# A change to a kernel

A Trainium2 kernel in raw Bass. Each change is traced through the code before it is run; then its result is given, and at the end why.

## The inputs

The reference program's inputs, by name, type and shape:

~~~text
L0_attn_x: float32 [2, 2048, 256]
L0_attn_Wq: float32 [256, 256]
L0_attn_bq: float32 [256]
L0_attn_Wk: float32 [256, 256]
L0_attn_bk: float32 [256]
L0_attn_Wv: float32 [256, 256]
L0_attn_bv: float32 [256]
L0_attn_Wo: float32 [256, 256]
L0_attn_bo: float32 [256]
L0_ffn_w_g: float32 [256, 8]
L0_ffn_c_fc: float32 [8, 256, 1024]
L0_ffn_c_proj: float32 [8, 1024, 256]
L0_c: float32 [2, 256]
L0_wmod: float32 [256, 1536]
~~~

## The kernel

This version passes the check below. Parts that the changes do not touch are left out, as marked.

~~~python
from contextlib import ExitStack
import numpy as np
import concourse.bass as bass
from concourse import mybir
B, T, D = 2, 2048, 256
N = B * T
H, DH = 16, 16
BH = B * H
NE, HID = 8, 1024
P = 128
TT = N // P
KC = D // P
CAP = int(2 * 1.25 * N / NE)
CAP += CAP % 2
SLOTS = NE * CAP
BLK = 256
NB = CAP // BLK
assert NB * BLK == CAP
TRASH = SLOTS + BLK
XROWS = TRASH + 2 * N
EPS = 1e-5
QT = 8
UQ = QT * P
NKT = T // P
VW = 32
KS = 6 * DH
PRO = 65
ROUTER_AT = 33000
PU = 33
def adaln_block(nc, x, wqk, bqk, wv, bv, wo, bo, wg, cfc, cproj, c, wmod, trig, consts, out):
    f32, bf16, i32, f32r = mybir.dt.float32, mybir.dt.bfloat16, mybir.dt.int32, mybir.dt.float32r
    ALU, ACT, AX = mybir.AluOpType, mybir.ActivationFunctionType, mybir.AxisListType
    qs = nc.dram_tensor("q_parts", [BH, 3 * DH, T], bf16, kind="Internal").ap()
    ks = nc.dram_tensor("k_parts", [BH, 3 * DH, T], bf16, kind="Internal").ap()
    os_ = nc.dram_tensor("o_heads", [2, BH, DH + 1, T], f32, kind="Internal").ap()
    linv = nc.dram_tensor("inv_sums", [BH, T], f32, kind="Internal").ap()
    xe = nc.dram_tensor("x_slots", [XROWS, D], f32, kind="Internal").ap()
    ye = nc.dram_tensor("y_slots", [SLOTS, D], f32, kind="Internal").ap()
    ctx = ExitStack()
    with ctx:
        def sb(name, shape, dt=f32, stack=ctx):
            return stack.enter_context(nc.sbuf_tensor(name, shape, dt))
        def sem(name):
            return ctx.enter_context(nc.semaphore(name))
        xs = sb("xs", [P, TT, D])
        cst = sb("cst", [P, 336])
        ident, tri = cst[:, 0:128], cst[:, 128:256]
        iota_m8 = cst[:, 256:264]
        trash_id = cst[:, 272:336]
        identb = sb("identb", [P, P], bf16)
        bc = sb("bc", [P, 4, B, D])
        GA, GB, CB, SB = range(4)
        bob = sb("bob", [P, D])
        wo_s = sb("wo_s", [P, KC, D])
        wg_s = sb("wg_s", [P, KC, NE])
        bv_s = sb("bv_s", [P, KC])
        modc = sb("modc", [P, 4, KC, B])
        stats = sb("stats", [P, TT, 6])
        mv = sb("mv", [P, TT, 2])
        std = sb("std", [P, TT])
        rstd = sb("rstd", [P, TT])
        lg = sb("lg", [P, TT, NE])
        pw = sb("pw", [P, 2, TT])
        idx = sb("idx", [P, 2, 2, TT], i32)
# ... lines 65 to 98 left out
        h2 = sb("h2", [P, TT, D], stack=epi)
        h2T = sb("h2T", [P, 2, KC, P], stack=epi)
        wog = sb("wog", [P, KC, D], stack=epi)
        gbo = sb("gbo", [P, D], stack=epi)
# ... lines 103 to 108 left out
        stg = sb("stg", [P, 2, HID * KC], stack=moe)
        w1p = [sb(f"w1{c_}", [P, 2, KC, HID], f32r, moe) for c_ in "hl"]
        w2p = [sb(f"w2{c_}", [P, 2, HID // P, D], f32r, moe) for c_ in "hl"]
# ... lines 112 to 117 left out
        ga_ = sb("gath", [P, 4, 2, D], stack=moe)
        moe.close()
        rt = ExitStack()
        sb("hold", [P, ROUTER_AT], stack=rt)
        oh = sb("oh", [P, 2, TT, NE], stack=rt)
        lw = sb("lw", [P, TT, NE], stack=rt)
        lw2 = sb("lw2", [P, TT, NE], stack=rt)
        sel = sb("sel", [P, TT, NE], stack=rt)
        m12 = sb("m12", [P, 4, TT], stack=rt)
        pf = sb("pf", [P, 2, 64, NE], stack=rt)
        rk = sb("rk", [P, 4, 2, TT], stack=rt)
        onesm = sb("onesm", [P, P], stack=rt)
        rt.close()
        ps = ctx.enter_context(nc.psum_tensor("ps", [P, 8, 512], f32))
        bank = [ps[:, b, :] for b in range(8)]
        names = """c_in w_in x_in0 x_in1 x_in2 x_in3 zero_set zero_out v_one
            sil_exp sil_rep modc_mm bc_mm mod_done dch pch ach std_in std_out xn_done xT_mm hT_done
            qk_mm qk_used v_mm v_used r_done hi_done mid_in mid_done lo_in lo_done parts_out0 parts_out1 idb
            mxld0 mxld1 exld0 exld1 item mxfree nm_done nmp_done shift0 shift1
            vst_done st_mm p_done pv_mm o_done oout0 oout1
            bo_mm bo_done wo_in l_in l_rec l_out lb_in cx_in cx_pool cx_dve wog_set xb_set h2_set wo_mm x1_done xn2_done
            h2T_mm h2T_done lg_mm lg_out
            ex_in ex_done oh_done cum_mm idx_done slots_in wt_in wt_hi wt_done xr_in0 xr_in1 tx_mm xT_hi xT_sb
            fc_mm hh_done ht_done hl_done pj_mm y_done y_out0 y_out1 g_in0 g_in1 g_in2 g_in3 comb out_done""".split()
        S = {n: sem(n) for n in names}
        block = ctx.enter_context(nc.Block())
# ... lines 144 to 148 left out
        def v1(i, a, c_):
            return i * a + c_
        NBODY = BH // 2
        SPLIT = NBODY // B
        TB = TT // B
        ZN = TRASH // P * D // 512
        GOES = ((0, H), (H, 2 * H - 2), (2 * H - 2, 2 * H))
        def chunks(go):
            h0, h1 = GOES[go]
            return [(c % KC, max(h0, 8 * c), min(h1, 8 * c + 8)) for c in range(h0 // 8, (h1 + 7) // 8)]
        FETCHED = [sum(len(chunks(j)) for j in range(go + 1)) for go in range(3)]
        @block.sync
        def _(sp):
# ... lines 162 to 168 left out
            def load_x(q):
                sp.dma_start(xs[:, 8 * q:8 * q + 8, :], xv[:, 8 * q:8 * q + 8, :]).then_inc(S[f"x_in{q}"], 16)
# ... lines 171 to 209 left out
            def body(i, last):
                for n in range(2):
                    head = i * 2 + n
                    final = last and n == 1
                    if not last:
                        sp.wait_ge(S["item"], v1(i, 4 * PU, PRO + 2 * PU * n))
                        load_stacks(qmx, kmx, n, i * 2 + (n + 2), S[f"mxld{n}"])
                    if not final:
                        if n or not isinstance(i, int):
                            sp.wait_ge(S["st_mm"], v1(i, 64, 32 * n))
                        load_stacks(qex, kex, 1 - n, i * 2 + (n + 1), S[f"exld{1 - n}"])
                    shift(n, 1, turned(i, 2 * n + 1))
                    for half in range(2):
                        sp.wait_ge(S["o_done"], v1(i, 4, 2 * n + half + 1))
                        for g in range(4):
                            q0 = UQ * half + 512 * (g % 2)
                            sp.dma_start(os_[g // 2, head, :, q0:q0 + 512],
                                         osb[32 * g:32 * g + DH + 1, :]).then_inc(S[f"oout{half}"], 16)
                        if half == 0 and not final:
                            shift(1 - n, 0, turned(i, 2 * n + 2))
            with sp.Fori(0, NBODY - 1) as i:
                body(i, False)
            body(NBODY - 1, True)
            sp.wait_ge(S["slots_in"], 2 * TT * 16)
            def load_rows_at(par, blk):
                sp.dma_start(xr[:, par], xe.rearrange("(g t p) d -> g p t d", p=P, t=2)[blk]) \
                    .then_inc(S[f"xr_in{par}"], 16)
# ... lines 237 to 258 left out
        def _(dve):
            V = nc.vector
            chain = [0]
            def link(ins):
                chain[0] += 1
                ins.then_inc(S["dch"], 1)
                dve.wait_ge(S["dch"], chain[0])
# ... lines 266 to 308 left out
            V.tensor_copy(rep[:, :, 0, :], bv_s[:].unsqueeze(2).broadcast_to([P, KC, P])).then_inc(S["bo_done"], 1)
            dve.wait_ge(S["bo_mm"], 1)
            V.tensor_tensor(bob[:], bank[5][:, 0:D], bob[:], ALU.add).then_inc(S["bo_done"], 1)
# ... lines 312 to 391 left out
            def batch_end(b):
                n0, n1 = TB * b, TB * b + TB
                dve.wait_ge(S["xb_set"], b + 1)
                for t in range(n0, n1 + 1):
                    if t < n1:
                        dve.wait_ge(S["wo_mm"], t + 1)
                        V.tensor_tensor(xs[:, t, :], bank[4 + t % 2][:, 0:D], xs[:, t, :], ALU.add) \
                            .then_inc(S["x1_done"], 1)
                    if t > n0:
                        dve.wait_ge(S["x1_done"], t)
                        last = V.bn_stats(stats[:, t - 1, :], xs[:, t - 1, :])
                link(last)
                for t in range(n0, n1):
                    last = V.bn_aggr(mv[:, t, :], stats[:, t, :])
                link(last)
                norm_std(3 + b, n0, n1)
                for t in range(n0, n1):
                    V.tensor_scalar(h2[:, t, :], xs[:, t, :], mv[:, t, 0:1], rstd[:, t:t + 1],
                                    ALU.subtract, ALU.mult).then_inc(S["xn2_done"], 1)
                dve.wait_ge(S["lg_mm"], TB * b + TB)
                V.tensor_copy(lg[:, TB * b:TB * b + TB, :],
                              bank[6][:, 0:TB * NE].rearrange("p (t e) -> p t e", e=NE)).then_inc(S["lg_out"], 1)
            with dve.Fori(0, SPLIT) as i:
                att_body(i, False)
            att_body(SPLIT, False)
            batch_end(0)
            with dve.Fori(SPLIT + 1, NBODY - 1) as i:
                att_body(i, False)
            att_body(NBODY - 1, True)
            inv_sums(2)
            dve.wait_ge(S["lb_in"], 32 * FETCHED[2])
            c_, h0, _ = chunks(2)[0]
            rows = slice(DH * (h0 % 8), P)
            V.tensor_tensor(cxT[rows, c_, :], cxT[rows, c_, :], lT[rows, c_, :], ALU.mult).then_inc(S["cx_dve"], 1)
            batch_end(1)
            dve.wait_ge(S["lg_out"], B)
            link(V.memset(onesm[:], 1.0))
            def over_e(a):
                return a.unsqueeze(2).broadcast_to([P, TT, NE])
            def over_t(a):
                return a.unsqueeze(1).broadcast_to([P, TT, NE])
            def pick(k, src):
                link(V.tensor_reduce(m12[:, k, :], src, AX.X, ALU.max))
                link(V.tensor_tensor(lw2[:], src, over_e(m12[:, k, :]), ALU.is_equal))
                link(V.tensor_tensor(lw2[:], lw2[:], over_t(iota_m8), ALU.mult))
                link(V.tensor_reduce(rk[:, 0, k, :], lw2[:], AX.X, ALU.min))
                link(V.tensor_tensor(oh[:, k], over_t(iota_m8), over_e(rk[:, 0, k, :]), ALU.is_equal))
            pick(0, lg[:])
            link(V.scalar_tensor_tensor(lw[:].rearrange("p t e -> p (t e)"), oh[:, 0].rearrange("p t e -> p (t e)"),
                                        -3.0e38, lg[:].rearrange("p t e -> p (t e)"), ALU.mult, ALU.add))
            pick(1, lw[:])
            V.tensor_tensor(sel[:], oh[:, 0], oh[:, 1], ALU.add).then_inc(S["oh_done"], 1)
            dve.wait_ge(S["oh_done"], 1)
            link(V.tensor_tensor(lw[:], lg[:], sel[:], ALU.mult))
            link(V.tensor_scalar(lw2[:], sel[:], -1.0, 1.0e9, ALU.add, ALU.mult))
            link(V.tensor_tensor(lw[:], lw[:], lw2[:], ALU.add))
            link(V.tensor_reduce(m12[:, 2, :], lw[:], AX.X, ALU.max))
            V.tensor_tensor(lw2[:], lw[:], over_e(m12[:, 2, :]), ALU.subtract).then_inc(S["ex_in"], 1)
            dve.wait_ge(S["ex_done"], 1)
            link(V.tensor_reduce(m12[:, 2, :], lw[:], AX.X, ALU.add))
            link(V.reciprocal(m12[:, 3, :], m12[:, 2, :]))
            for k in range(2):
                link(V.tensor_tensor(lw2[:], lw[:], oh[:, k], ALU.mult))
                link(V.tensor_reduce(rk[:, 1, k, :], lw2[:], AX.X, ALU.add))
                link(V.tensor_tensor(pw[:, k, :], rk[:, 1, k, :], m12[:, 3, :], ALU.mult))
            dve.wait_ge(S["cum_mm"], 2)
            tot = bank[6].rearrange("p (t e) -> p t e", e=NE)
            link(V.memset(pf[:, 0, 0:1, :], 0.0))
            link(V.tensor_copy(pf[:, 0, 1:64, :], tot[:, 0:63, :]))
            cur = 0
            for s in (1, 2, 4, 8, 16, 32):
                link(V.tensor_copy(pf[:, 1 - cur, 0:s, :], pf[:, cur, 0:s, :]))
                link(V.tensor_tensor(pf[:, 1 - cur, s:64, :], pf[:, cur, s:64, :], pf[:, cur, 0:64 - s, :], ALU.add))
                cur = 1 - cur
            link(V.tensor_tensor(pf[:, cur], pf[:, cur], bank[5].rearrange("p (t e) -> p t e", e=NE), ALU.add))
            for k in range(2):
                link(V.tensor_tensor(lw[:], pf[:, cur, 32 * k:32 * k + 32, :], oh[:, k], ALU.mult))
                link(V.tensor_reduce(rk[:, 1, k, :], lw[:], AX.X, ALU.add))
            link(V.tensor_scalar(rk[:, 2], rk[:, 1], float(CAP), None, ALU.is_lt))
            link(V.tensor_scalar(rk[:, 0], rk[:, 0], 8.0, float(CAP), ALU.add, ALU.mult))
            link(V.tensor_tensor(rk[:, 0], rk[:, 0], rk[:, 1], ALU.add))
            link(V.tensor_tensor(pw[:], pw[:], rk[:, 2], ALU.mult))
            link(V.tensor_tensor(rk[:, 3], rk[:, 0], rk[:, 2], ALU.mult))
            link(V.tensor_copy(idx[:, 1], rk[:, 3]))
            tid = trash_id.rearrange("p (k t) -> p k t", k=2)
            link(V.tensor_tensor(rk[:, 1], rk[:, 0], tid, ALU.subtract))
            link(V.tensor_tensor(rk[:, 1], rk[:, 1], rk[:, 2], ALU.mult))
            link(V.tensor_tensor(rk[:, 1], rk[:, 1], tid, ALU.add))
            V.tensor_copy(idx[:, 0], rk[:, 1]).then_inc(S["idx_done"], 1)
            def low_parts(i, n):
                for hf in range(2):
                    dve.wait_ge(S["ht_done"], v1(i, 4 * NB, 2 * n + hf + 1))
# ... lines 484 to 486 left out
            def xt_out(i, n):
                dve.wait_ge(S["tx_mm"], v1(i, 2 * NB, n + 1))
                if not (isinstance(i, int) and i * 2 * NB + n < 2):
                    dve.wait_ge(S["fc_mm"], v1(i, 4 * NB, 2 * (n - 1)))
                src = bank[6 + n % 2].rearrange("p (k s) -> p k s", k=KC)
                V.tensor_copy(xTp[0][:, n % 2], src).then_inc(S["xT_hi"], 1)
# ... lines 493 to 521 left out
        def _(act):
            A = nc.scalar
# ... lines 524 to 572 left out
            def exp_step(i, c_):
                act.wait_ge(S["st_mm"], v1(i, 64, c_ + 1))
                if not (isinstance(i, int) and i == 0 and c_ < 4):
                    act.wait_ge(S["pv_mm"], v1(i, 32, c_ // 2 - 1))
                s = c_ % 2
                A.activation(pr[:, c_ % 4, :], ps[:, 2 * s:2 * s + 2, :].rearrange("p a n -> p (a n)"), ACT.Exp,
                             scale=0.25).then_inc(S["p_done"], 1)
            def att_body(i, last, split=False):
                for u in range(4):
                    for k in range(NKT):
                        if not ((last or split) and u == 3 and k >= NKT - 2):
                            exp_step(i, NKT * u + k + 2)
                    act.wait_ge(S["pv_mm"], v1(i, 32, NKT // 2 * (u + 1)))
                    if isinstance(i, int) and i == 0 and u == 0:
                        act.wait_ge(S["zero_out"], 16 * ZN)
                    else:
                        act.wait_ge(S[f"oout{(u + 1) % 2}"], v1(i, 128, 64 * ((u + 1) // 2)))
                    A.activation(osb[:], bank[7], ACT.Copy).then_inc(S["o_done"], 1)
            def batch_end(b):
                n0 = TB * b
                act.wait_ge(S["std_in"], 3 + b)
                A.activation(std[:, n0:n0 + TB], std[:, n0:n0 + TB], ACT.Sqrt).then_inc(S["std_out"], 1)
                for t in range(n0, n0 + TB):
                    act.wait_ge(S["h2T_mm"], t + 1)
                    if t >= 2:
                        act.wait_ge(S["lg_mm"], t - 1)
                    for k in range(KC):
                        A.activation(h2T[:, t % 2, k, :], bank[4 + t % 2][:, P * k:P * k + P], ACT.Identity,
                                     scale=modc[:, 3, k, b:b + 1], bias=modc[:, 2, k, b:b + 1]) \
                            .then_inc(S["h2T_done"], 1)
            exp_step(0, 0)
            exp_step(0, 1)
            att_body(0, False)
# ... lines 606 to 612 left out
                att_body(i, False)
            att_body(NBODY - 1, True)
            batch_end(1)
            act.wait_ge(S["ex_in"], 1)
            A.activation(lw[:], lw2[:], ACT.Exp).then_inc(S["ex_done"], 1)
            def gelu(i, n):
                for hf in range(2):
                    act.wait_ge(S["fc_mm"], v1(i, 4 * NB, 2 * n + hf + 1))
                    if hf == 0 and not (isinstance(i, int) and i * 2 * NB + n < 2):
                        act.wait_ge(S["pj_mm"], v1(i, 4 * NB, 2 * (n - 1)))
                    src = ps[:, 2 * hf:2 * hf + 2, :].rearrange("p a n -> p (a n)")
                    A.activation(hdp[0][:, n % 2, 4 * hf:4 * hf + 4, :].rearrange("p m s -> p (m s)"), src,
# ... lines 625 to 635 left out
        def _(pool):
            G = nc.gpsimd
# ... lines 638 to 659 left out
            def att_body(i, last):
                for n in range(2):
                    if not (last and n == 1):
                        if not (isinstance(i, int) and i == 0 and n == 0):
                            pool.wait_ge(S["pv_mm"], v1(i, 32, 16 * n))
                        stage_values(i, 1 - n, i * 2 + (n + 1))
                    for half in range(2):
                        if (not last or n == 0) and not (isinstance(i, int) and i == SPLIT and n + half == 2):
                            split_max(i, 2 * n + half + 3, half)
                        if isinstance(i, int) and i == SPLIT:
                            if n == 0 and half == 0:
                                load_sums(0)
                            elif n == 0:
                                load_outputs(0)
                            else:
                                normalise(0, n - 1 + half)
                        if last:
                            if n == 0 and half == 0:
                                load_sums(1)
                            elif n == 0:
                                load_outputs(1)
                            else:
                                normalise(1, n - 1 + half)
            def load_sums(go):
                h0, h1 = GOES[go]
                for half in range(2):
                    pool.wait_ge(S[f"oout{half}"], h1 * 4 * 16)
                for half in range(2):
                    if half:
                        pool.wait_ge(S["l_in"], 32 * go + 16)
                    pool.dma_start(ls[0:8 * (h1 - h0), :], os_[half, h0:h1, DH, :],
                                   accum_op=ALU.add if half else ALU.bypass).then_inc(S["l_in"], 16)
            def load_outputs(go):
                h0, h1 = GOES[go]
                if go < 2:
                    pool.wait_ge(S["bo_done"], 2)
                    if go:
                        pool.wait_ge(S["wo_mm"], TB)
                    for k in range(KC):
                        G.tensor_tensor(wog[:, k, :], wo_s[:, k, :], bc[:, GA, go], ALU.mult).then_inc(S["wog_set"], 1)
                    G.tensor_tensor(gbo[:], bob[:], bc[:, GA, go], ALU.mult).then_inc(S["wog_set"], 1)
                    pool.wait_ge(S["wog_set"], 3 * go + 3)
                    tiles = xs[:, TB * go:TB * go + TB, :]
                    G.tensor_tensor(tiles, tiles, gbo[:].unsqueeze(1).broadcast_to([P, TB, D]), ALU.add) \
                        .then_inc(S["xb_set"], 1)
                pool.wait_ge(S["l_rec"], go + 1)
                pool.dma_start(linv[h0:h1, :], ls[0:8 * (h1 - h0), :]).then_inc(S["l_out"], 16)
                pool.wait_ge(S["l_out"], 16 * (go + 1))
                for k, a, b in chunks(go):
                    rows = slice(DH * (a % 8), DH * (a % 8) + DH * (b - a))
                    pool.dma_start(cxT[rows, k, :], os_[0, a:b, 0:DH, :]).then_inc(S["cx_in"], 16)
                pool.wait_ge(S["cx_in"], 16 * FETCHED[go])
                for k, a, b in chunks(go):
                    rows = slice(DH * (a % 8), DH * (a % 8) + DH * (b - a))
                    pool.dma_start(cxT[rows, k, :], os_[1, a:b, 0:DH, :], accum_op=ALU.add).then_inc(S["lb_in"], 16)
                    pool.dma_start(lT[rows, k, :], linv[a:b, :].unsqueeze(1).broadcast_to([b - a, DH, T])) \
                        .then_inc(S["lb_in"], 16)
# ... lines 717 to 735 left out
            w2v = cproj.rearrange("e (k p) n -> e p k n", p=P)
            def load_weights(e):
                if e:
                    pool.wait_ge(S["wt_done"], 2 * e)
                pool.dma_start(stg[:, 0, :].rearrange("p (k n) -> p k n", k=KC), w1v[e]).then_inc(S["wt_in"], 16)
                pool.dma_start(stg[:, 1, :].rearrange("p (k n) -> p k n", n=D), w2v[e]).then_inc(S["wt_in"], 16)
            def split_weights(e):
                pool.wait_ge(S["wt_in"], 32 * (e + 1))
                if e >= 2:
                    pool.wait_ge(S["pj_mm"], 2 * NB * (e - 1))
                for j, w in enumerate((w1p, w2p)):
                    hi, lo = (w[c_][:, e % 2].rearrange("p k n -> p (k n)") for c_ in range(2))
                    G.tensor_copy(hi, stg[:, j, :]).then_inc(S["wt_hi"], 1)
                    pool.wait_ge(S["wt_hi"], 2 * e + j + 1)
                    G.tensor_tensor(lo, stg[:, j, :], hi.bitcast(f32), ALU.subtract).then_inc(S["wt_done"], 1)
            att_body(0, False)
            with pool.Fori(1, SPLIT) as i:
                att_body(i, False)
            att_body(SPLIT, False)
# ... lines 755 to 760 left out
            load_outputs(2)
            pool.wait_ge(S["o_done"], 2 * BH)
            load_weights(0)
            h_rows(1)
            split_weights(0)
            load_weights(1)
            split_weights(1)
            pool.wait_ge(S["idx_done"], 1)
            pool.wait_ge(S["zero_out"], 16 * ZN)
            pool.wait_ge(S["h2_set"], 8)
            for t in range(TT):
                for k in range(2):
                    pool.indirect_dma_start(out=xe, out_offset=bass.IndirectOffsetOnAxis(ap=idx[:, 0, k, t:t + 1], axis=0),
                                            in_=h2[:, t, :], in_offset=None).then_inc(S["slots_in"], 16)
            for e in range(2, NE):
                load_weights(e)
                split_weights(e)
            for par in range(2):
                pool.wait_ge(S[f"y_out{par}"], NE * NB // 2 * 16)
            for t in range(TT):
                if t >= 4:
# ... lines 782 to 787 left out
        def _(pe):
            M = nc.tensor.matmul
# ... lines 790 to 846 left out
            def scoresT(i, c_):
                n, half, k = c_ // 32 % 2, c_ // NKT % 2, c_ % NKT
                if not (isinstance(i, int) and i == 0 and c_ < 2):
                    pe.wait_ge(S["p_done"], v1(i, 64, c_ - 1))
                s = c_ % 2
                for j in range(2):
                    q0 = UQ * half + 512 * j
                    m = M(bank[2 * s + j], kex[:, n, P * k:P * k + P], qex[:, n, q0:q0 + 512], start=True, stop=True)
                m.then_inc(S["st_mm"], 1)
# ... lines 856 to 882 left out
            pe.wait_ge(S["v_used"], 32)
            scoresT(0, 0)
            scoresT(0, 1)
            def att_body(i, last):
                for u in range(4):
                    n, half = u // 2, u % 2
                    quiet = last and u >= 2
                    base = PRO + PU * u
                    for k in range(0, NKT, 2):
                        c_ = NKT * u + k
                        def maxima(m):
                            if not quiet:
                                score(i, 1 - n, base + m + (m >= 10), QT * half + m // 4, m % 4, True)
                        if not quiet and k == 0 and half == 0:
                            pe.wait_ge(S[f"mxld{1 - n}"], v1(i, 96, 96 * (n + 1)))
                        more = not (last and c_ == 62)
                        if more:
                            if k == NKT - 2:
                                unit_ready(i, c_ + 2)
                            scoresT(i, c_ + 2)
                        maxima(2 * k)
                        maxima(2 * k + 1)
                        if k == 4 and not (last and u == 3):
                            turn(i, base + (0 if quiet else 10), (u + 1) % 2, u + 2)
                        if more:
                            scoresT(i, c_ + 3)
                        maxima(2 * k + 2)
                        weigh(i, c_)
                        maxima(2 * k + 3)
            def logits(t):
                pe.wait_ge(S["h2T_done"], 2 * (t + 1))
                for k in range(KC):
                    m = M(bank[6][:, NE * (t % TB):NE * (t % TB) + NE], h2T[:, t % 2, k, :], wg_s[:, k, :],
                          start=(k == 0), stop=(k == KC - 1))
                m.then_inc(S["lg_mm"], 1)
            def batch_end(b):
                n0 = TB * b
                items = PRO + PU * 4 * (SPLIT + 1) if b == 0 else PRO + PU * (2 * BH - 2) + 1
                pe.wait_ge(S["mxfree"], items)
                pe.wait_ge(S["cx_pool"], 8 * b + 8)
                if b:
                    pe.wait_ge(S["cx_dve"], 1)
                pe.wait_ge(S["xb_set"], b + 1)
                for t in range(n0, n0 + TB):
                    if t >= n0 + 2:
                        pe.wait_ge(S["x1_done"], t - 1)
                    for k in range(KC):
                        m = M(bank[4 + t % 2][:, 0:D], cxT[:, k, P * (t - n0):P * (t - n0) + P], wog[:, k, :],
                              start=(k == 0), stop=(k == KC - 1))
                    m.then_inc(S["wo_mm"], 1)
                for t in range(n0, n0 + TB):
                    pe.wait_ge(S["xn2_done"], t + 1)
                    pe.wait_ge(*((S["h2T_done"], 2 * (t - 1)) if t >= n0 + 2 else (S["x1_done"], n0 + TB)))
                    for k in range(KC):
                        m = nc.tensor.transpose(bank[4 + t % 2][:, P * k:P * k + P], h2[:, t, P * k:P * k + P],
                                                ident)
                    m.then_inc(S["h2T_mm"], 1)
                    if t > n0:
                        logits(t - 1)
                logits(n0 + TB - 1)
                pe.wait_ge(S["lg_out"], b + 1)
# ... lines 944 to 949 left out
                att_body(i, False)
            att_body(NBODY - 1, True)
            batch_end(1)
            pe.wait_ge(S["oh_done"], 1)
            ohf = oh[:].rearrange("p k t e -> p (k t e)")
            M(bank[5], tri, ohf, start=True, stop=True).then_inc(S["cum_mm"], 1)
            M(bank[6], onesm[:], ohf, start=True, stop=True).then_inc(S["cum_mm"], 1)
            def turn_rows(i, n):
                pe.wait_ge(S[f"xr_in{n % 2}"], v1(i, 16 * NB, 16 * (n // 2 + 1)))
                if not (isinstance(i, int) and i * 2 * NB + n < 2):
                    pe.wait_ge(S["xT_sb"], v1(i, 2 * NB, n - 1))
                for k in range(KC):
                    for t in range(2):
                        m = nc.tensor.transpose(bank[6 + n % 2][:, BLK * k + P * t:BLK * k + P * t + P],
                                                xr[:, n % 2, t, P * k:P * k + P], ident)
                m.then_inc(S["tx_mm"], 1)
            pe.wait_ge(S["idx_done"], 1)
            turn_rows(0, 0)
            PAIRS = ((0, 0), (0, 1), (1, 0))
            def moe_body(i, last):
# ... lines 970 to 1005 left out
_ORDER = ["x", "wqk", "bqk", "wv", "bv", "wo", "bo", "wg", "cfc", "cproj", "c", "wmod", "trig", "consts"]
def kernel(L0_attn_x, L0_attn_Wq, L0_attn_bq, L0_attn_Wk, L0_attn_bk, L0_attn_Wv, L0_attn_bv, L0_attn_Wo,
# ... lines 1008 to 1015 left out
    ang = np.tile((np.arange(T, dtype=np.float32)[:, None] * inv[None]).T, (H, 1))
# ... lines 1017 to 1033 left out
    args = [nc.dram_tensor(k, arrays[k].shape, mybir.dt.from_np(arrays[k].dtype), kind="ExternalInput").ap()
            for k in _ORDER]
    out = nc.dram_tensor("out", (B, T, D), mybir.dt.float32, kind="ExternalOutput").ap()
# ... lines 1037 to 1040 left out
~~~

## The check

Each version is built for the chip and then run in the instruction-level simulator with its race detector on. The run must end, and the outputs must be finite and agree with the reference within bounds. A version can fail by a data race, a semaphore race, a deadlock, NaN or inf, wrong values, a read of memory that it has not written, or a refusal by the build. The simulator fills memory that was never written with NaN and refuses most reads of bytes that still belong to an earlier tile.

## Change 1, to the kernel above

~~~diff
--- before.py
+++ after.py
@@ -25,7 +25,6 @@
 VW = 32
 KS = 6 * DH
 PRO = 65
-ROUTER_AT = 33000
 PU = 33
 def adaln_block(nc, x, wqk, bqk, wv, bv, wo, bo, wg, cfc, cproj, c, wmod, trig, consts, out):
     f32, bf16, i32, f32r = mybir.dt.float32, mybir.dt.bfloat16, mybir.dt.int32, mybir.dt.float32r
@@ -118,14 +117,17 @@
         ga_ = sb("gath", [P, 4, 2, D], stack=moe)
         moe.close()
         rt = ExitStack()
-        sb("hold", [P, ROUTER_AT], stack=rt)
-        oh = sb("oh", [P, 2, TT, NE], stack=rt)
-        lw = sb("lw", [P, TT, NE], stack=rt)
-        lw2 = sb("lw2", [P, TT, NE], stack=rt)
-        sel = sb("sel", [P, TT, NE], stack=rt)
-        m12 = sb("m12", [P, 4, TT], stack=rt)
-        pf = sb("pf", [P, 2, 64, NE], stack=rt)
-        rk = sb("rk", [P, 4, 2, TT], stack=rt)
+        sb("hold", [P, BH * NKT * (DH + 1)], stack=rt)
+        oh = sb("oh", [P, B, 2, TT // B, NE], stack=rt)
+        lw = sb("lw", [P, B, TT // B, NE], stack=rt)
+        lw2 = sb("lw2", [P, B, TT // B, NE], stack=rt)
+        sel = sb("sel", [P, B, TT // B, NE], stack=rt)
+        m12 = sb("m12", [P, 2, B, TT // B], stack=rt)
+        rk = sb("rk", [P, 6, 2, TT // B], stack=rt)
+        lim = sb("lim", [P, TT // B], stack=rt)
+        pf = sb("pf", [P, 2, 2, TT // B + 1, NE], stack=rt)
+        base = sb("base", [P, 2, NE], stack=rt)
+        first0 = sb("first0", [P, NE], stack=rt)
         onesm = sb("onesm", [P, P], stack=rt)
         rt.close()
         ps = ctx.enter_context(nc.psum_tensor("ps", [P, 8, 512], f32))
@@ -136,7 +138,7 @@
             mxld0 mxld1 exld0 exld1 item mxfree nm_done nmp_done shift0 shift1
             vst_done st_mm p_done pv_mm o_done oout0 oout1
             bo_mm bo_done wo_in l_in l_rec l_out lb_in cx_in cx_pool cx_dve wog_set xb_set h2_set wo_mm x1_done xn2_done
-            h2T_mm h2T_done lg_mm lg_out
+            h2T_mm h2T_act h2T_dve lg_mm lg_out
             ex_in ex_done oh_done cum_mm idx_done slots_in wt_in wt_hi wt_done xr_in0 xr_in1 tx_mm xT_hi xT_sb
             fc_mm hh_done ht_done hl_done pj_mm y_done y_out0 y_out1 g_in0 g_in1 g_in2 g_in3 comb out_done""".split()
         S = {n: sem(n) for n in names}
@@ -230,6 +232,11 @@
             with sp.Fori(0, NBODY - 1) as i:
                 body(i, False)
             body(NBODY - 1, True)
+            w1v = cfc.rearrange("e (k p) n -> e p k n", p=P)
+            w2v = cproj.rearrange("e (k p) n -> e p k n", p=P)
+            sp.wait_ge(S["wt_done"], 2)
+            sp.dma_start(stg[:, 0, :].rearrange("p (k n) -> p k n", k=KC), w1v[1]).then_inc(S["wt_in"], 16)
+            sp.dma_start(stg[:, 1, :].rearrange("p (k n) -> p k n", n=D), w2v[1]).then_inc(S["wt_in"], 16)
             sp.wait_ge(S["slots_in"], 2 * TT * 16)
             def load_rows_at(par, blk):
                 sp.dma_start(xr[:, par], xe.rearrange("(g t p) d -> g p t d", p=P, t=2)[blk]) \
@@ -405,9 +412,17 @@
                     last = V.bn_aggr(mv[:, t, :], stats[:, t, :])
                 link(last)
                 norm_std(3 + b, n0, n1)
-                for t in range(n0, n1):
-                    V.tensor_scalar(h2[:, t, :], xs[:, t, :], mv[:, t, 0:1], rstd[:, t:t + 1],
-                                    ALU.subtract, ALU.mult).then_inc(S["xn2_done"], 1)
+                for t in range(n0, n1 + 2):
+                    if t < n1:
+                        V.tensor_scalar(h2[:, t, :], xs[:, t, :], mv[:, t, 0:1], rstd[:, t:t + 1],
+                                        ALU.subtract, ALU.mult).then_inc(S["xn2_done"], 1)
+                    if t >= n0 + 2:
+                        u = t - 2
+                        dve.wait_ge(S["h2T_mm"], u + 1)
+                        if u >= 2:
+                            dve.wait_ge(S["lg_mm"], u - 1)
+                        V.tensor_scalar(h2T[:, u % 2, 1, :], bank[4 + u % 2][:, P:2 * P], modc[:, 3, 1, b:b + 1],
+                                        modc[:, 2, 1, b:b + 1], ALU.mult, ALU.add).then_inc(S["h2T_dve"], 1)
                 dve.wait_ge(S["lg_mm"], TB * b + TB)
                 V.tensor_copy(lg[:, TB * b:TB * b + TB, :],
                               bank[6][:, 0:TB * NE].rearrange("p (t e) -> p t e", e=NE)).then_inc(S["lg_out"], 1)
@@ -418,6 +433,62 @@
             with dve.Fori(SPLIT + 1, NBODY - 1) as i:
                 att_body(i, False)
             att_body(NBODY - 1, True)
+            V.memset(onesm[:], 1.0)
+            V.memset(base[:], 0.0)
+            def over_e(a):
+                shape = list(a.shape) + [NE]
+                return a.unsqueeze(len(a.shape)).broadcast_to(shape)
+            def over_t(a):
+                return a.unsqueeze(1).broadcast_to([P, TB, NE])
+            def pick(b, k, src):
+                link(V.tensor_reduce(m12[:, 0, b], src, AX.X, ALU.max))
+                link(V.tensor_tensor(lw2[:, b], src, over_e(m12[:, 0, b]), ALU.is_equal))
+                link(V.tensor_tensor(lw2[:, b], lw2[:, b], over_t(iota_m8), ALU.mult))
+                link(V.tensor_reduce(rk[:, 0, k, :], lw2[:, b], AX.X, ALU.min))
+                return V.tensor_tensor(oh[:, b, k], over_t(iota_m8), over_e(rk[:, 0, k, :]), ALU.is_equal)
+            def flat(a):
+                return a.rearrange("p t e -> p (t e)")
+            def place(b):
+                logit = lg[:, TB * b:TB * b + TB, :]
+                link(pick(b, 0, logit))
+                link(V.scalar_tensor_tensor(flat(lw[:, b]), flat(oh[:, b, 0]), -3.0e38, flat(logit),
+                                            ALU.mult, ALU.add))
+                pick(b, 1, lw[:, b]).then_inc(S["oh_done"], 1)
+                link(V.tensor_copy(pf[:, 0, :, 0, :], base[:]))
+                dve.wait_ge(S["cum_mm"], b + 1)
+                cum, tot = (bank[5][:, 256 * j:256 * j + 256].rearrange("p (k t e) -> p k t e", k=2, e=NE)
+                            for j in range(2))
+                link(V.tensor_copy(pf[:, 0, :, 1:TB + 1, :], tot))
+                cur = 0
+                for n in (1, 2, 4, 8, 16):
+                    a_, b_ = pf[:, cur], pf[:, 1 - cur]
+                    V.tensor_copy(b_[:, :, 0:n, :], a_[:, :, 0:n, :])
+                    link(V.tensor_tensor(b_[:, :, n:, :], a_[:, :, n:, :], a_[:, :, 0:TB + 1 - n, :], ALU.add))
+                    cur = 1 - cur
+                V.tensor_copy(base[:], pf[:, cur, :, TB, :])
+                link(V.tensor_tensor(pf[:, cur, :, 0:TB, :], pf[:, cur, :, 0:TB, :], cum, ALU.add))
+                V.tensor_tensor(lw2[:, b], oh[:, b, 1], over_t(base[:, 0]), ALU.mult)
+                link(V.tensor_tensor(pf[:, cur, :, 0:TB, :], pf[:, cur, :, 0:TB, :], oh[:, b], ALU.mult))
+                V.tensor_reduce(rk[:, 2, 1, :], lw2[:, b], AX.X, ALU.add)
+                link(V.tensor_reduce(rk[:, 1], pf[:, cur, :, 0:TB, :], AX.X, ALU.add))
+                V.tensor_copy(rk[:, 2, 0, :], rk[:, 1, 0, :])
+                V.tensor_scalar(rk[:, 3, 0, :], rk[:, 1, 0, :], 0.0, None, ALU.add)
+                V.tensor_scalar(rk[:, 3, 1, :], rk[:, 1, 1, :], -1.0, float(CAP - 1), ALU.mult, ALU.add)
+                V.tensor_scalar(rk[:, 0], rk[:, 0], 8.0, float(CAP), ALU.add, ALU.mult)
+                link(V.tensor_tensor(rk[:, 2, 1, :], rk[:, 2, 1, :], rk[:, 1, 1, :], ALU.add))
+                V.tensor_scalar(rk[:, 4], rk[:, 2], float(CAP), None, ALU.is_lt)
+                link(V.tensor_tensor(rk[:, 0], rk[:, 0], rk[:, 3], ALU.add))
+                tid = trash_id.rearrange("p (k t) -> p k t", k=2)[:, :, TB * b:TB * b + TB]
+                V.tensor_tensor(rk[:, 3], rk[:, 0], rk[:, 4], ALU.mult)
+                link(V.tensor_tensor(rk[:, 1], rk[:, 0], tid, ALU.subtract))
+                V.tensor_copy(idx[:, 1, :, TB * b:TB * b + TB], rk[:, 3])
+                link(V.tensor_tensor(rk[:, 1], rk[:, 1], rk[:, 4], ALU.mult))
+                link(V.tensor_tensor(rk[:, 1], rk[:, 1], tid, ALU.add))
+                V.tensor_copy(idx[:, 0, :, TB * b:TB * b + TB], rk[:, 1]).then_inc(S["idx_done"], 1)
+                if b == 0:
+                    V.tensor_copy(lim[:], rk[:, 2, 1, :])
+                link(V.tensor_copy(pw[:, :, TB * b:TB * b + TB], rk[:, 4]))
+            place(0)
             inv_sums(2)
             dve.wait_ge(S["lb_in"], 32 * FETCHED[2])
             c_, h0, _ = chunks(2)[0]
@@ -425,59 +496,36 @@
             V.tensor_tensor(cxT[rows, c_, :], cxT[rows, c_, :], lT[rows, c_, :], ALU.mult).then_inc(S["cx_dve"], 1)
             batch_end(1)
             dve.wait_ge(S["lg_out"], B)
-            link(V.memset(onesm[:], 1.0))
-            def over_e(a):
-                return a.unsqueeze(2).broadcast_to([P, TT, NE])
-            def over_t(a):
-                return a.unsqueeze(1).broadcast_to([P, TT, NE])
-            def pick(k, src):
-                link(V.tensor_reduce(m12[:, k, :], src, AX.X, ALU.max))
-                link(V.tensor_tensor(lw2[:], src, over_e(m12[:, k, :]), ALU.is_equal))
-                link(V.tensor_tensor(lw2[:], lw2[:], over_t(iota_m8), ALU.mult))
-                link(V.tensor_reduce(rk[:, 0, k, :], lw2[:], AX.X, ALU.min))
-                link(V.tensor_tensor(oh[:, k], over_t(iota_m8), over_e(rk[:, 0, k, :]), ALU.is_equal))
-            pick(0, lg[:])
-            link(V.scalar_tensor_tensor(lw[:].rearrange("p t e -> p (t e)"), oh[:, 0].rearrange("p t e -> p (t e)"),
-                                        -3.0e38, lg[:].rearrange("p t e -> p (t e)"), ALU.mult, ALU.add))
-            pick(1, lw[:])
-            V.tensor_tensor(sel[:], oh[:, 0], oh[:, 1], ALU.add).then_inc(S["oh_done"], 1)
-            dve.wait_ge(S["oh_done"], 1)
-            link(V.tensor_tensor(lw[:], lg[:], sel[:], ALU.mult))
-            link(V.tensor_scalar(lw2[:], sel[:], -1.0, 1.0e9, ALU.add, ALU.mult))
-            link(V.tensor_tensor(lw[:], lw[:], lw2[:], ALU.add))
-            link(V.tensor_reduce(m12[:, 2, :], lw[:], AX.X, ALU.max))
-            V.tensor_tensor(lw2[:], lw[:], over_e(m12[:, 2, :]), ALU.subtract).then_inc(S["ex_in"], 1)
-            dve.wait_ge(S["ex_done"], 1)
-            link(V.tensor_reduce(m12[:, 2, :], lw[:], AX.X, ALU.add))
-            link(V.reciprocal(m12[:, 3, :], m12[:, 2, :]))
-            for k in range(2):
-                link(V.tensor_tensor(lw2[:], lw[:], oh[:, k], ALU.mult))
-                link(V.tensor_reduce(rk[:, 1, k, :], lw2[:], AX.X, ALU.add))
-                link(V.tensor_tensor(pw[:, k, :], rk[:, 1, k, :], m12[:, 3, :], ALU.mult))
-            dve.wait_ge(S["cum_mm"], 2)
-            tot = bank[6].rearrange("p (t e) -> p t e", e=NE)
-            link(V.memset(pf[:, 0, 0:1, :], 0.0))
-            link(V.tensor_copy(pf[:, 0, 1:64, :], tot[:, 0:63, :]))
-            cur = 0
-            for s in (1, 2, 4, 8, 16, 32):
-                link(V.tensor_copy(pf[:, 1 - cur, 0:s, :], pf[:, cur, 0:s, :]))
-                link(V.tensor_tensor(pf[:, 1 - cur, s:64, :], pf[:, cur, s:64, :], pf[:, cur, 0:64 - s, :], ALU.add))
-                cur = 1 - cur
-            link(V.tensor_tensor(pf[:, cur], pf[:, cur], bank[5].rearrange("p (t e) -> p t e", e=NE), ALU.add))
-            for k in range(2):
-                link(V.tensor_tensor(lw[:], pf[:, cur, 32 * k:32 * k + 32, :], oh[:, k], ALU.mult))
-                link(V.tensor_reduce(rk[:, 1, k, :], lw[:], AX.X, ALU.add))
-            link(V.tensor_scalar(rk[:, 2], rk[:, 1], float(CAP), None, ALU.is_lt))
-            link(V.tensor_scalar(rk[:, 0], rk[:, 0], 8.0, float(CAP), ALU.add, ALU.mult))
-            link(V.tensor_tensor(rk[:, 0], rk[:, 0], rk[:, 1], ALU.add))
-            link(V.tensor_tensor(pw[:], pw[:], rk[:, 2], ALU.mult))
-            link(V.tensor_tensor(rk[:, 3], rk[:, 0], rk[:, 2], ALU.mult))
-            link(V.tensor_copy(idx[:, 1], rk[:, 3]))
-            tid = trash_id.rearrange("p (k t) -> p k t", k=2)
-            link(V.tensor_tensor(rk[:, 1], rk[:, 0], tid, ALU.subtract))
-            link(V.tensor_tensor(rk[:, 1], rk[:, 1], rk[:, 2], ALU.mult))
-            link(V.tensor_tensor(rk[:, 1], rk[:, 1], tid, ALU.add))
-            V.tensor_copy(idx[:, 0], rk[:, 1]).then_inc(S["idx_done"], 1)
+            V.tensor_copy(first0[:], base[:, 0])
+            place(1)
+            def weights():
+                link(V.tensor_tensor(first0[:], base[:, 0], first0[:], ALU.subtract))
+                link(V.tensor_tensor(lw2[:, 0], oh[:, 0, 1], over_t(first0[:]), ALU.mult))
+                link(V.tensor_reduce(rk[:, 5, 0, :], lw2[:, 0], AX.X, ALU.add))
+                link(V.tensor_tensor(lim[:], lim[:], rk[:, 5, 0, :], ALU.add))
+                link(V.tensor_scalar(pw[:, 1, 0:TB], lim[:], float(CAP), None, ALU.is_lt))
+                all_ = lambda a: a.rearrange("p b t e -> p (b t) e")
+                link(V.tensor_tensor(sel[:], oh[:, :, 0], oh[:, :, 1], ALU.add))
+                link(V.tensor_tensor(all_(lw[:]), lg[:], all_(sel[:]), ALU.mult))
+                link(V.tensor_scalar(lw2[:], sel[:], -1.0, 1.0e9, ALU.add, ALU.mult))
+                link(V.tensor_tensor(lw[:], lw[:], lw2[:], ALU.add))
+                link(V.tensor_reduce(m12[:, 0], lw[:], AX.X, ALU.max))
+                V.tensor_tensor(lw2[:], lw[:], over_e(m12[:, 0]), ALU.subtract).then_inc(S["ex_in"], 1)
+                dve.wait_ge(S["ex_done"], 1)
+                link(V.tensor_reduce(m12[:, 0], lw[:], AX.X, ALU.add))
+                link(V.reciprocal(m12[:, 1], m12[:, 0]))
+                one = m12[:, 1].rearrange("p b t -> p (b t)")
+                for k in range(2):
+                    link(V.tensor_tensor(lw2[:], lw[:], oh[:, :, k], ALU.mult))
+                    link(V.tensor_reduce(m12[:, 0], lw2[:], AX.X, ALU.add))
+                    link(V.tensor_tensor(pw[:, k, :], m12[:, 0].rearrange("p b t -> p (b t)"), pw[:, k, :], ALU.mult))
+                    link(V.tensor_tensor(pw[:, k, :], one, pw[:, k, :], ALU.mult))
+            weights()
+            for e in range(2):
+                for j, w in enumerate((w1p, w2p)):
+                    hi, lo = (w[c_][:, e].rearrange("p k n -> p (k n)") for c_ in range(2))
+                    dve.wait_ge(S["wt_hi"], 2 * e + j + 1)
+                    V.tensor_tensor(lo, stg[:, j, :], hi.bitcast(f32), ALU.subtract).then_inc(S["wt_done"], 1)
             def low_parts(i, n):
                 for hf in range(2):
                     dve.wait_ge(S["ht_done"], v1(i, 4 * NB, 2 * n + hf + 1))
@@ -596,10 +644,9 @@
                     act.wait_ge(S["h2T_mm"], t + 1)
                     if t >= 2:
                         act.wait_ge(S["lg_mm"], t - 1)
-                    for k in range(KC):
-                        A.activation(h2T[:, t % 2, k, :], bank[4 + t % 2][:, P * k:P * k + P], ACT.Identity,
-                                     scale=modc[:, 3, k, b:b + 1], bias=modc[:, 2, k, b:b + 1]) \
-                            .then_inc(S["h2T_done"], 1)
+                    A.activation(h2T[:, t % 2, 0, :], bank[4 + t % 2][:, 0:P], ACT.Identity,
+                                 scale=modc[:, 3, 0, b:b + 1], bias=modc[:, 2, 0, b:b + 1]) \
+                        .then_inc(S["h2T_act"], 1)
             exp_step(0, 0)
             exp_step(0, 1)
             att_body(0, False)
@@ -613,8 +660,15 @@
                 att_body(i, False)
             att_body(NBODY - 1, True)
             batch_end(1)
+            def high_parts(e):
+                act.wait_ge(S["wt_in"], 32 * (e + 1))
+                for j, w in enumerate((w1p, w2p)):
+                    A.activation(w[0][:, e].rearrange("p k n -> p (k n)"), stg[:, j, :], ACT.Copy) \
+                        .then_inc(S["wt_hi"], 1)
+            high_parts(0)
             act.wait_ge(S["ex_in"], 1)
             A.activation(lw[:], lw2[:], ACT.Exp).then_inc(S["ex_done"], 1)
+            high_parts(1)
             def gelu(i, n):
                 for hf in range(2):
                     act.wait_ge(S["fc_mm"], v1(i, 4 * NB, 2 * n + hf + 1))
@@ -669,6 +723,7 @@
                         if isinstance(i, int) and i == SPLIT:
                             if n == 0 and half == 0:
                                 load_sums(0)
+                                scale_by_ga(0)
                             elif n == 0:
                                 load_outputs(0)
                             else:
@@ -676,6 +731,7 @@
                         if last:
                             if n == 0 and half == 0:
                                 load_sums(1)
+                                scale_by_ga(1)
                             elif n == 0:
                                 load_outputs(1)
                             else:
@@ -689,19 +745,19 @@
                         pool.wait_ge(S["l_in"], 32 * go + 16)
                     pool.dma_start(ls[0:8 * (h1 - h0), :], os_[half, h0:h1, DH, :],
                                    accum_op=ALU.add if half else ALU.bypass).then_inc(S["l_in"], 16)
+            def scale_by_ga(b):
+                pool.wait_ge(S["bo_done"], 2)
+                if b:
+                    pool.wait_ge(S["wo_mm"], TB)
+                for k in range(KC):
+                    G.tensor_tensor(wog[:, k, :], wo_s[:, k, :], bc[:, GA, b], ALU.mult).then_inc(S["wog_set"], 1)
+                G.tensor_tensor(gbo[:], bob[:], bc[:, GA, b], ALU.mult).then_inc(S["wog_set"], 1)
+                pool.wait_ge(S["wog_set"], 3 * b + 3)
+                tiles = xs[:, TB * b:TB * b + TB, :]
+                G.tensor_tensor(tiles, tiles, gbo[:].unsqueeze(1).broadcast_to([P, TB, D]), ALU.add) \
+                    .then_inc(S["xb_set"], 1)
             def load_outputs(go):
                 h0, h1 = GOES[go]
-                if go < 2:
-                    pool.wait_ge(S["bo_done"], 2)
-                    if go:
-                        pool.wait_ge(S["wo_mm"], TB)
-                    for k in range(KC):
-                        G.tensor_tensor(wog[:, k, :], wo_s[:, k, :], bc[:, GA, go], ALU.mult).then_inc(S["wog_set"], 1)
-                    G.tensor_tensor(gbo[:], bob[:], bc[:, GA, go], ALU.mult).then_inc(S["wog_set"], 1)
-                    pool.wait_ge(S["wog_set"], 3 * go + 3)
-                    tiles = xs[:, TB * go:TB * go + TB, :]
-                    G.tensor_tensor(tiles, tiles, gbo[:].unsqueeze(1).broadcast_to([P, TB, D]), ALU.add) \
-                        .then_inc(S["xb_set"], 1)
                 pool.wait_ge(S["l_rec"], go + 1)
                 pool.dma_start(linv[h0:h1, :], ls[0:8 * (h1 - h0), :]).then_inc(S["l_out"], 16)
                 pool.wait_ge(S["l_out"], 16 * (go + 1))
@@ -748,6 +804,17 @@
                     G.tensor_copy(hi, stg[:, j, :]).then_inc(S["wt_hi"], 1)
                     pool.wait_ge(S["wt_hi"], 2 * e + j + 1)
                     G.tensor_tensor(lo, stg[:, j, :], hi.bitcast(f32), ALU.subtract).then_inc(S["wt_done"], 1)
+            def scatter(b):
+                pool.wait_ge(S["idx_done"], b + 1)
+                pool.wait_ge(S["h2_set"], 4 * b + 4)
+                pool.wait_ge(S["zero_out"], 16 * ZN)
+                if b:
+                    pool.wait_ge(S["slots_in"], 2 * TB * 16)
+                for t in range(TB * b, TB * b + TB):
+                    for k in range(2):
+                        pool.indirect_dma_start(out=xe, out_offset=bass.IndirectOffsetOnAxis(
+                            ap=idx[:, 0, k, t:t + 1], axis=0), in_=h2[:, t, :], in_offset=None) \
+                            .then_inc(S["slots_in"], 16)
             att_body(0, False)
             with pool.Fori(1, SPLIT) as i:
                 att_body(i, False)
@@ -761,17 +828,9 @@
             load_outputs(2)
             pool.wait_ge(S["o_done"], 2 * BH)
             load_weights(0)
+            scatter(0)
             h_rows(1)
-            split_weights(0)
-            load_weights(1)
-            split_weights(1)
-            pool.wait_ge(S["idx_done"], 1)
-            pool.wait_ge(S["zero_out"], 16 * ZN)
-            pool.wait_ge(S["h2_set"], 8)
-            for t in range(TT):
-                for k in range(2):
-                    pool.indirect_dma_start(out=xe, out_offset=bass.IndirectOffsetOnAxis(ap=idx[:, 0, k, t:t + 1], axis=0),
-                                            in_=h2[:, t, :], in_offset=None).then_inc(S["slots_in"], 16)
+            scatter(1)
             for e in range(2, NE):
                 load_weights(e)
                 split_weights(e)
@@ -883,6 +942,11 @@
             pe.wait_ge(S["v_used"], 32)
             scoresT(0, 0)
             scoresT(0, 1)
+            def count_pairs(b):
+                pe.wait_ge(S["oh_done"], b + 1)
+                ohf = oh[:, b].rearrange("p k t e -> p (k t e)")
+                M(bank[5][:, 0:256], tri, ohf, start=True, stop=True)
+                M(bank[5][:, 256:512], onesm[:], ohf, start=True, stop=True).then_inc(S["cum_mm"], 1)
             def att_body(i, last):
                 for u in range(4):
                     n, half = u // 2, u % 2
@@ -902,6 +966,8 @@
                             scoresT(i, c_ + 2)
                         maxima(2 * k)
                         maxima(2 * k + 1)
+                        if last and u == 2 and k == 12:
+                            count_pairs(0)
                         if k == 4 and not (last and u == 3):
                             turn(i, base + (0 if quiet else 10), (u + 1) % 2, u + 2)
                         if more:
@@ -910,7 +976,8 @@
                         weigh(i, c_)
                         maxima(2 * k + 3)
             def logits(t):
-                pe.wait_ge(S["h2T_done"], 2 * (t + 1))
+                pe.wait_ge(S["h2T_act"], t + 1)
+                pe.wait_ge(S["h2T_dve"], t + 1)
                 for k in range(KC):
                     m = M(bank[6][:, NE * (t % TB):NE * (t % TB) + NE], h2T[:, t % 2, k, :], wg_s[:, k, :],
                           start=(k == 0), stop=(k == KC - 1))
@@ -932,7 +999,11 @@
                     m.then_inc(S["wo_mm"], 1)
                 for t in range(n0, n0 + TB):
                     pe.wait_ge(S["xn2_done"], t + 1)
-                    pe.wait_ge(*((S["h2T_done"], 2 * (t - 1)) if t >= n0 + 2 else (S["x1_done"], n0 + TB)))
+                    if t >= n0 + 2:
+                        pe.wait_ge(S["h2T_act"], t - 1)
+                        pe.wait_ge(S["h2T_dve"], t - 1)
+                    else:
+                        pe.wait_ge(S["x1_done"], n0 + TB)
                     for k in range(KC):
                         m = nc.tensor.transpose(bank[4 + t % 2][:, P * k:P * k + P], h2[:, t, P * k:P * k + P],
                                                 ident)
@@ -950,10 +1021,7 @@
                 att_body(i, False)
             att_body(NBODY - 1, True)
             batch_end(1)
-            pe.wait_ge(S["oh_done"], 1)
-            ohf = oh[:].rearrange("p k t e -> p (k t e)")
-            M(bank[5], tri, ohf, start=True, stop=True).then_inc(S["cum_mm"], 1)
-            M(bank[6], onesm[:], ohf, start=True, stop=True).then_inc(S["cum_mm"], 1)
+            count_pairs(1)
             def turn_rows(i, n):
                 pe.wait_ge(S[f"xr_in{n % 2}"], v1(i, 16 * NB, 16 * (n // 2 + 1)))
                 if not (isinstance(i, int) and i * 2 * NB + n < 2):
@@ -963,7 +1031,7 @@
                         m = nc.tensor.transpose(bank[6 + n % 2][:, BLK * k + P * t:BLK * k + P * t + P],
                                                 xr[:, n % 2, t, P * k:P * k + P], ident)
                 m.then_inc(S["tx_mm"], 1)
-            pe.wait_ge(S["idx_done"], 1)
+            pe.wait_ge(S["idx_done"], B)
             turn_rows(0, 0)
             PAIRS = ((0, 0), (0, 1), (1, 0))
             def moe_body(i, last):
~~~

### Trace

1. Inventory, in diff order.
- `ROUTER_AT` goes. `hold` becomes 32·16·17 = 8704 fp32 = 34816 B. `oh lw lw2 sel m12 rk pf` are reshaped per batch; `lim base first0` are new.
- Semaphores: `h2T_done` splits into `h2T_act` and `h2T_dve`.
- SP issues weight load 1 after `wt_done` >= 2.
- VectorE `batch_end` takes half k=1 of h2T from bank 4/5.
- VectorE gains `place(0)`, `place(1)`, `weights()` and the low weight parts for e=0,1.
- ScalarE keeps half k=0, and gains `high_parts`.
- Pool: `scale_by_ga` moves earlier, `scatter(b)` replaces one scatter, and splits 0 and 1 go.
- PE: `count_pairs(b)` uses bank 5 only, batch 0's inside the last attention body. `logits` and the transposes wait on two semaphores. The `idx_done` wait becomes B.

2. Does the h2T pipeline close? VectorE at t=0,1 only normalises. At t=2 it normalises tile 2, then waits `h2T_mm` >= 1. PE transposes 0 after `xn2_done` 1, transposes 1 after 2, then `logits(0)` waits act 1 and dve 1. VectorE gives dve 1 without needing logits. At u=2 it waits `lg_mm` >= 1, which is logits(0), issued before transpose 2. At t=16 and 17 of batch 0 it handles u=14 and 15, so `h2T_dve` reaches 16. Batch 1 starts at u=16 with `lg_mm` >= 15, already met. No cycle.

3. Buffer reuse there: transpose t waits both counts >= t-1, so tile t-2 has left its bank on both engines. h2T slot t%2 is rewritten after `lg_mm` >= t-1, which is logits(t-2). VectorE's operands are one PSUM tensor and two fp32 [P,1] scalars from `modc`, which is legal.

4. Can ScalarE and VectorE read the same bank together? Yes: both wake on `h2T_mm` >= t+1, one on columns 0:P, the other on P:2P of bank 4+t%2, all quadrants. The Trainium skill's PSUM page says simultaneous reads by two engines in one bank and quadrant collide on silicon, even at disjoint columns. Nothing orders the pair. Both are reads and the bytes are disjoint, so there is no data hazard; whether the simulator's detector counts read against read is not shown. This stays an open risk.

5. `count_pairs(0)` sits at u=2, k=12 of the last body and waits `oh_done` >= 1. VectorE gives that after its own last body. Could that body need a later PE product? `quiet` removes maxima for u >= 2, and the last `turn` is issued at u=2, k=4, before k=12. VectorE's body is left out, but no printed PE item feeds it afterwards. No cycle appears.

6. Bank 5: earlier maxima or turn readers on VectorE precede `oh_done`. Its two matmuls fill columns 0:256 and 256:512; each is a complete group, so clearing written-bits harms neither. VectorE reads `cum` and `tot` under links. PE's next bank 5 write is in `batch_end(1)`, behind `cx_dve` >= 1, which VectorE issues after `place(0)`. For b=1, `oh_done` 2 follows every VectorE read of bank 5, and ScalarE's reads were awaited by `logits`. `turn_rows` writes bank 6 after `idx_done` 2, past the logit copy.

7. Unlinked VectorE pairs. The VectorE page warns that its drain does not make a read-after-write safe. In the scan, the copy of `0:n` carries no link, but the following add does, and the queue is strict FIFO, so that wait covers both before the next round. `oh[:, b, 1]` is written by `pick`; the linked `pf` copy stands before its reader. `base` copy, then linked add, then the `lw2` reader. `rk[:, 2, 1]` reduce, then linked reduce, then reader. `rk[:, 4]` is followed by the linked add before the `rk[:, 3]` product. `idx[:, 1]` reads `rk[:, 3]` after the linked subtract. `lim` and `pw` read completed values. All are covered.

8. Arithmetic. The scan has 17 entries and shifts 1 to 16, so entry t = base + totals before t, and entry 16 is the new base. First choices take slot r1; second choices take CAP-1-r2 and are kept if F+r2 < CAP. Then CAP-1-r2 >= F, so it meets no first choice. Batch 0 uses only its own F. What if batch 1 adds first choices? `weights` adds base-first0 to `lim` and recomputes `pw[:, 1, 0:TB]`. A slot taken over is rewritten by `scatter(1)`, which waits `slots_in` >= 2·16·16 = 512, all of batch 0's. The overtaken pair has weight 0 on a finite row. SP still waits 1024.

9. `weights` shapes: `over_e(m12[:, 0])` is [P,2,16,8]; `all_` merges to [P,32,8] against `lg`; both `pw` factors are [P,32]. `m12[:, 1]` holds the reciprocal while `m12[:, 0]` is reused. Batch 0 scratch in `lw` may be overwritten, since `weights` rebuilds it from `lg` and `oh`.

10. Weight chain: pool load 0 brings `wt_in` to 32; ScalarE brings `wt_hi` to 1, 2; VectorE waits 1, 2 and brings `wt_done` to 2; SP then loads 1 into `stg`, `wt_in` 64; ScalarE 3, 4; VectorE `wt_done` 4; pool's e=2 waits 4 and expects `wt_hi` 5. Each increment source is ordered behind the last. Cycle? ScalarE runs Exp before `high_parts(1)`, and VectorE needs only Exp before its low parts. It runs through.

11. Space and overlap. Router scratch is about 9 KB from byte 34816 of its stack. Relative to `stg`, 16384 B holds `stg`, w1 high runs to 32768, w1 low to 49152. If both stacks share a base with nothing before `stg`, scratch falls inside w1 low, which VectorE writes only after `weights()`, with PE's reads behind `cum_mm` and ScalarE's behind `ex_done`. ScalarE's early high parts miss it. The attention buffer lying there during `place(0)`, and lines 103 to 108, are left out; the `hold` figure matches a values array, but no overlap can be established.

12. Pool: `scale_by_ga(1)` still waits `wo_mm` >= 16 before replacing `wog`; PE still waits `xb_set`. `scatter(b)` waits index, h2 rows and zeroed slots; `h_rows` is partly left out, its 4 per batch agreeing with the former total 8. `pw` now ends after `idx_done`, but low parts, hence expert results, follow `weights`.

13. Weighing: no certain fault is found. The riskiest new accesses are the scratch written during attention, whose neighbours are unseen, and bank 5, closed by `cx_dve` placed after `place(0)`. The shared bank reads could yield B if reads count. A pass is forecast.

Verdict before the run: it passes the check (chance of passing: 69 in 100).

### Result

The version failed with a data race.

~~~text
PsumBankConflict: PSUM bank conflict (core 0): Activation READ(ps) and the earlier DVE READ(ps) both use PSUM bank 4, partitions 0-31, and nothing orders them: the earlier instruction is DVE instruction #1573 and engine Activation is only synchronized with DVE instructions through #1570.
Prior Instruction I-2078 : DVE TensorScalarPtr wait:S[h2T_mm]>=1 out=[dt.float32@h2T_set+128:[[512, 128], [1, 128]]] in=[dt.float32@ps_set+2176:[[4096, 128], [1, 128]], dt.float32@modc_set+14:[[16, 128], [1, 1]], dt.float32@modc_set+10:[[16, 128], [1, 1]]] op0=AluOpType.mult reverse0=False op1=AluOpType.add reverse1=False apply_transpose=False is_tensor_scalar_addr=False is_scalar_tensor_tensor=False is_tensor_tensor_scan=False negate_second_output=False  update:S[h2T_dve]++1
Current Instruction I-4937 : ACT Activation wait:S[h2T_mm]>=1 out=[dt.float32@h2T_set:[[512, 128], [1, 128]]] in=[dt.float32@ps_set+2048:[[4096, 128], [1, 128]], dt.float32@modc_set+8:[[16, 128], [1, 1]], dt.float32@modc_set+12:[[16, 128], [1, 1]], 0] func=ActivationFunctionType.Identity  update:S[h2T_act]++1
~~~

## Trying a fix

Step 4 found it. DVE #1573, the `h2T_dve` product, and the Activation feeding `h2T_act` both wait only on `h2T_mm` >= 1 and read bank 4. DVE must also wait for `h2T_act` at `u + 1`; this leaves ScalarE free of a wait on DVE.

~~~diff
--- before.py
+++ after.py
@@ -420,4 +420,5 @@
                         u = t - 2
                         dve.wait_ge(S["h2T_mm"], u + 1)
+                        dve.wait_ge(S["h2T_act"], u + 1)
                         if u >= 2:
                             dve.wait_ge(S["lg_mm"], u - 1)
~~~

ScalarE raises `h2T_act` once per tile, so `u + 1` means its read of tile u has ended. Its next read of that bank follows a transpose that waits for `h2T_dve`, which closes the other direction. ScalarE waits on no DVE product of the same tile, so no cycle forms. The fault came in batch 0, so `place(0)`, its scratch under left-out neighbours and the weight chain were not reached; that is the main remaining risk. Chance of passing: 70 in 100.

The patched version stopped with an error in the simulator.

~~~text
RuntimeError: Attempt to update semaphore #179 wt_in but it's being used by a software dma
~~~

### A second try, on top of the first

The bank conflict of the first try is gone, and a fault that it hid shows. The message names `wt_in` (#179) as used by a software DMA and updated from elsewhere. Pool raises it in `load_weights(0)`, which is software descriptor generation. The change added the `w1v[1]` and `w2v[1]` loads on SP, a hardware queue, and they raise `wt_in` too. No other printed semaphore gets increments from both kinds of queue by this change. SP needs a semaphore of its own, which keeps the early load there. `high_parts(1)` then waits for 32 on it, and `high_parts(0)` for 32 on `wt_in`. Pool issues loads 0 and 2 onward, so before split e it has issued e loads: `split_weights(e)` must count 32·e, where 32·(e + 1) would deadlock.

~~~diff
--- before.py
+++ after.py
@@ -140,5 +140,5 @@
             bo_mm bo_done wo_in l_in l_rec l_out lb_in cx_in cx_pool cx_dve wog_set xb_set h2_set wo_mm x1_done xn2_done
             h2T_mm h2T_act h2T_dve lg_mm lg_out
-            ex_in ex_done oh_done cum_mm idx_done slots_in wt_in wt_hi wt_done xr_in0 xr_in1 tx_mm xT_hi xT_sb
+            ex_in ex_done oh_done cum_mm idx_done slots_in wt_in wt_sp wt_hi wt_done xr_in0 xr_in1 tx_mm xT_hi xT_sb
             fc_mm hh_done ht_done hl_done pj_mm y_done y_out0 y_out1 g_in0 g_in1 g_in2 g_in3 comb out_done""".split()
         S = {n: sem(n) for n in names}
@@ -236,6 +236,6 @@
             w2v = cproj.rearrange("e (k p) n -> e p k n", p=P)
             sp.wait_ge(S["wt_done"], 2)
-            sp.dma_start(stg[:, 0, :].rearrange("p (k n) -> p k n", k=KC), w1v[1]).then_inc(S["wt_in"], 16)
-            sp.dma_start(stg[:, 1, :].rearrange("p (k n) -> p k n", n=D), w2v[1]).then_inc(S["wt_in"], 16)
+            sp.dma_start(stg[:, 0, :].rearrange("p (k n) -> p k n", k=KC), w1v[1]).then_inc(S["wt_sp"], 16)
+            sp.dma_start(stg[:, 1, :].rearrange("p (k n) -> p k n", n=D), w2v[1]).then_inc(S["wt_sp"], 16)
             sp.wait_ge(S["slots_in"], 2 * TT * 16)
             def load_rows_at(par, blk):
@@ -663,5 +663,5 @@
             batch_end(1)
             def high_parts(e):
-                act.wait_ge(S["wt_in"], 32 * (e + 1))
+                act.wait_ge(S["wt_sp" if e else "wt_in"], 32)
                 for j, w in enumerate((w1p, w2p)):
                     A.activation(w[0][:, e].rearrange("p k n -> p (k n)"), stg[:, j, :], ACT.Copy) \
@@ -798,5 +798,5 @@
                 pool.dma_start(stg[:, 1, :].rearrange("p (k n) -> p k n", n=D), w2v[e]).then_inc(S["wt_in"], 16)
             def split_weights(e):
-                pool.wait_ge(S["wt_in"], 32 * (e + 1))
+                pool.wait_ge(S["wt_in"], 32 * e)
                 if e >= 2:
                     pool.wait_ge(S["pj_mm"], 2 * NB * (e - 1))
~~~

Each weight semaphore now has one issuing queue. `wt_in` reaches 32 at load 0 and 64 at load 2, which is what split 2 waits for; load 7 brings 224, which is 32·7. Load 2 still waits for `wt_done` 4, so it follows both reads of the SP load. SP issues only after `wt_done` 2, behind `weights()`, so the router probably ran through. One more semaphore is taken, and the expert loop and final values are still unseen. Chance of passing: 80 in 100.

The patched version passed the check.

Both faults are gone and the whole check passes; the patched version was not run on a chip. The patch cures them. It gives up reading both halves of one tile together, but neighbouring tiles can still overlap. "Free of a wait on DVE" and "ScalarE waits on no DVE product of the same tile" hold only for that tile's `h2T_dve`: the transpose behind `h2T_mm` needs `xn2_done`. Transposes 16 and 17 wait for `x1_done` instead of `h2T_dve`; `logits(15)`, before them in the PE queue, has already waited for `h2T_dve` 16.

## Why change 1 failed

The deciding rule for the first fault is in the Trainium skill's PSUM page: two engines may not use one bank and quadrant unordered, reads and disjoint columns included. In the original kernel ScalarE alone read both halves of a transposed tile, so no second reader had to be ordered.

A chip would be harmed if the streams overlap: that page reports `PSUM_COLLISION` and mostly wrong data for colliding readers.

The second fault has another rule, which the second message shows: the simulator refuses an update from outside to a semaphore that a software DMA uses. The two loads were not in flight together, since SP waited for `wt_done` >= 2, so the sum of the counts was right and the sharing itself was refused. The skill's DMA page likewise advises a dedicated semaphore for DMA. Before the change every printed weight load was issued by Pool. What a chip does with the shared semaphore is not shown by these runs.

The trace in hindsight. Step 4 found the exact pair and said "Nothing orders the pair", then discounted it to an open risk: "Both are reads and the bytes are disjoint, so there is no data hazard". That contradicts the page it had just cited, which gives wrong data for read against read at disjoint columns. The two waits on `h2T_mm`, at `u + 1` and `t + 1`, with no semaphore between the readers, were enough to count the pair as a fault before the run.

Step 13 repeated the error. It wrote "no certain fault is found", and ranked the scratch area and the `cx_dve` ordering above the pair already shown to be unordered.

Step 3's count argument is sound for the PE's reuse of the bank, but it orders the PE against the readers and never the two reads of one tile against each other.

Step 10 added up `wt_in` correctly as 32 and then 64, and its order of events holds. Its "It runs through" did not hold for the version as changed, because the update was refused. It did not ask which kind of queue issues each load: Pool the first and SP the second. The patched version keeps that order and gives each queue its own semaphore.

To carry over. When a change splits the evacuation of one PSUM tile between ScalarE and VectorE, check whether both halves lie in the same bank and quadrant; if they do and no semaphore orders the two reads, count it as a bank conflict even at disjoint columns. When it moves a DMA from Pool to SP and Pool's DMAs still raise the old semaphore, give the moved DMA its own semaphore and recount the waits on the old one.
